# A change to a kernel

A Trainium2 kernel in raw Bass. Each change is traced through the code before it is run; then its result is given, and at the end why.

## The inputs

From the reference program:

~~~python
kernel_name = 'mk_xattn_seq_d4_seqx_r2_28bf42'
~~~

The reference program's inputs, by name, type and shape:

~~~text
x: float32 [4, 1024, 512]
ctx_2048: float32 [4, 64, 1024]
mask_S_fk1: float32 [1024]
mask_S_fk0: float32 [1024]
L0_xattn_wq: float32 [512, 512]
L0_xattn_wk: float32 [1024, 128]
L0_xattn_wv: float32 [1024, 128]
L0_xattn_wo: float32 [512, 512]
L0_xattn_norm_w: float32 [512]
L1_xattn_Wq: float32 [512, 1024]
L1_xattn_Wk: float32 [1024, 1024]
L1_xattn_Wv: float32 [1024, 1024]
L1_xattn_Wo: float32 [1024, 512]
L1_xattn_bo: float32 [512]
L1_xattn_token_indices_A: int32 [2]
L1_xattn_token_indices_B: int32 [2]
L2_xattn_wq: float32 [512, 512]
L2_xattn_wk: float32 [1024, 128]
L2_xattn_wv: float32 [1024, 128]
L2_xattn_wo: float32 [512, 512]
L2_xattn_norm_w: float32 [512]
L3_xattn_Wq: float32 [512, 1024]
L3_xattn_Wk: float32 [1024, 1024]
L3_xattn_Wv: float32 [1024, 1024]
L3_xattn_Wo: float32 [1024, 512]
L3_xattn_bo: float32 [512]
L3_xattn_token_indices_A: int32 [2]
L3_xattn_token_indices_B: int32 [2]
~~~

## The kernel

This version passes the check below. Parts that the changes do not touch are left out, as marked.

~~~python
from contextlib import ExitStack
import numpy as np
import concourse.bass as bass
from concourse import mybir
F32 = mybir.dt.float32
F32R = mybir.dt.float32r
I32 = mybir.dt.int32
ALU = mybir.AluOpType
ACT = mybir.ActivationFunctionType
AX_X = mybir.AxisListType.X
P = 128
BATCH = 4
TOKENS = 1024
D = 512
DC = D // P
KEYS = 64
CTX = 1024
CC = CTX // P
HEADS = 16
KVH = 4
HD_G = D // HEADS
HK = HEADS * KEYS
KC = HK // P
BLK = 512
NBLK = TOKENS // BLK
TT = BLK // P
HALF = 512
HH = HALF // KEYS
STEPS = 8
PAIRS = 2
ITS = PAIRS * BATCH
G_SCALE = float(np.float32(1.0) / np.sqrt(np.float32(HD_G)))
M_SCALE = 0.125
SUPPRESS = 20.0
EPS = 1e-5
AUX = TT * NBLK * KEYS + DC
def bass_cross_attention_stack(nc, xT, ctxT, wkvM, wkvG, wqG, woG, wqM, woM, normw, bo, masks, idx, xs):
    ctx = ExitStack()
    with ctx:
        def sb(name, shape, dt=F32):
            return ctx.enter_context(nc.sbuf_tensor(name, shape, dt))
        def sem(name):
            return ctx.enter_context(nc.semaphore(name))
        sFM = nc.dram_tensor("s_fm", (PAIRS, KC, DC, P, BATCH, P), F32, kind="Internal").ap()
        sFN = nc.dram_tensor("s_fn", (PAIRS, KC, BATCH // 2, 2, P, D), F32, kind="Internal").ap()
        sKG = nc.dram_tensor("s_kg", (PAIRS, P, 2, BATCH, KEYS), F32, kind="Internal").ap()
        sVG = nc.dram_tensor("s_vg", (PAIRS, BATCH, KEYS, P), F32, kind="Internal").ap()
        sAux = nc.dram_tensor("s_aux", (PAIRS, P, AUX), F32, kind="Internal").ap()
# ... lines 49 to 52 left out
        X = [sb(f"x{b}", [P, DC, BLK]) for b in range(NBLK)]
# ... lines 54 to 62 left out
        wqo = sb("wqo", [P, 2, DC, D], F32R)
        wraw = sb("wraw", [P, DC, D])
        ring = sb("ring", [P, 4, BLK])
        spare = sb("spare", [P, BLK])
        aux = sb("aux", [P, AUX])
# ... lines 68 to 80 left out
        def bank(name):
            return ctx.enter_context(nc.psum_tensor(name, [P, 512], F32))
        OB = [bank(f"OB{c}") for c in range(4)]
        TB = bank("TB")
        MX = bank("MX")
        SB = [bank(f"SB{i}") for i in range(2)]
        FB = [OB[2], OB[3], TB, MX]
        names = ("cx_hi cx_lo w_hi w_lo made taken g_hi kv_hi f_hi f_lo folded ev_a ev_d "
                 "ld_w ws_scaled ws_hi ws_lo c_in c_norm "
                 "c_made c_f c_eq c_m1 c_m2 c_m3 c_both c_sel c_scale bias_a bias_b aux_st zero idented ld_vg "
                 "ld_kg ld_x0 ld_x1 ld_aux stored0 stored1 scores copied biased maxed evac shifted "
                 "exped hsummed summed normed trans prodd pt_hi pt_lo mixed ot_hi ot_lo outd xnew xb_hi xb_lo_p xb_lo_d "
                 "qchunk qd q_hi q_lo x_hi x_lo x_sq rmsd sq_added powd invd fold_hi fa_lo fb_lo").split()
        S = {n: sem("s_" + n) for n in names}
        w_in = [sem(f"s_w_in{i}") for i in range(4)]
        f_in = [sem(f"s_f_in{i}") for i in range(4)]
        f_st = [sem(f"s_f_st{i}") for i in range(6)]
        wg_in = [sem(f"s_wg_in{i}") for i in range(4)]
        cx_in = [sem(f"s_cx_in{i}") for i in range(2)]
        g_st = [sem(f"s_g_st{i}") for i in range(PAIRS)]
        ld_ring = [sem(f"s_ld_ring{i}") for i in range(4)]
        block = ctx.enter_context(nc.Block())
        cx = prob[0][:, 0:2, :].rearrange("p a (b n) -> p (a b) n", n=BATCH * KEYS)
        w32 = [prob[1][:, s, :].rearrange("p (c m) -> p c m", c=CC) for s in range(4)]
        wG = X[0][:, :, :].rearrange("p a n -> p (a n)").rearrange("p (s c m) -> p s c m", s=2, c=CC)
        cxhl = xhl[:, :, :, :].rearrange("p s a (b n) -> p s (a b) n", n=BATCH * KEYS)
        flatN = foldN[:, :, :, :].rearrange("p s c n -> p (s c n)")
        whl = [flatN[:, i * 2048:(i + 1) * 2048].rearrange("p (s c m) -> p s c m", s=2, c=CC) for i in range(4)]
        f32 = [X[1][:, i, :] for i in range(4)]
        fhl = [pT[:, i, :, :] for i in range(2)]
        kv = [foldM[:, :, i, 0:BATCH * KEYS] for i in range(2)]
        stK = [xqhl[:, lp, 0, :].rearrange("p (s n) -> p s n", s=2) for lp in range(PAIRS)]
        stV = [pF[:, lp, 0:2 * P].rearrange("p (h n) -> p h n", h=2) for lp in range(PAIRS)]
        kG4 = kG[:, :, :].rearrange("p s (j n) -> p s j n", j=KVH)
        cst = sqsum[:, 0:64]
        idxi = small[:, 56:64].bitcast(I32)
        GROUP = 3
        MASKED = 2 * PAIRS * KC
        AFTER = 3
        EARLY = MASKED - STEPS
        ALL = PAIRS * GROUP + MASKED
        def g_step(lp, i):
            return i if lp == 0 else GROUP + (AFTER + i + 1) + i
        def m_step(n):
            return GROUP + n + min(max(n - AFTER, 0), GROUP)
        lower = prob[0][:, 0:2, :].rearrange("p a (o n) -> p (a o) n", n=BLK)
        upper = prob[0][:, 2:4, :].rearrange("p a (o n) -> p (a o) n", n=BLK)
        STAGES = (ring, lower, upper, X[0], wraw, X[1])
        HOME = ((0, 2, 4, 0, 2, 4, 0, 2) + (3, 1, 2) * 5 + (3,)
                + (4, 3, 4, 3, 4, 3, 5, 3))
        def staged(n):
            return STAGES[HOME[n]]
        def uses(n):
            return HOME[:n].count(HOME[n])
        def stores(home):
            return HOME.count(home)
        def own(n, i, r):
            if n // KC % 2 == 0:
                flat = staged(n)[:, 2 * i:2 * i + 2, :].rearrange("p o (b h k) -> p (o b) h k", b=BATCH, h=2)
                return flat[:, :, r, :], FB[2 * i + r][:, :].rearrange("p (ob k) -> p ob k", k=KEYS)
            return staged(n)[:, 2 * i + r, :], FB[2 * i + r][:, :]
        def t_bank(ph, t):
            return MX if t % 2 else TB
        def kg_part(it, r):
            src = sKG[it // BATCH].rearrange("(j d) s b k -> b d s j k", d=HD_G)[it % BATCH]
            return kG4[32 * r:32 * r + 32, :, :, KEYS * r:KEYS * (r + 1)].bitcast(F32), src
        def fold_part(i, part):
            if i < 8:
                return foldM[:, part, i % 4, (i // 4) * HALF:(i // 4 + 1) * HALF]
            return foldN[:, part, i - 8, :]
        @block.sync
        def _(sp):
            for h in range(2):
                sp.dma_start(cx[:, 4 * h:4 * h + 4], ctxT[:, 4 * h:4 * h + 4]).then_inc(cx_in[h], 16)
                sp.dma_start(wG[:, 0, 4 * h:4 * h + 4], wkvG[0, 0, :, 4 * h:4 * h + 4]).then_inc(wg_in[h], 16)
            for h in range(2):
                sp.dma_start(wG[:, 1, 4 * h:4 * h + 4], wkvG[0, 1, :, 4 * h:4 * h + 4]).then_inc(wg_in[2 + h], 16)
            def w_load(n):
                if n >= 4:
                    sp.wait_ge(S["w_lo"], n - 3)
                sp.dma_start(w32[n % 4], wkvM[n]).then_inc(w_in[n % 4], 16)
            def f_load(n):
                if n >= 4:
                    sp.wait_ge(S["f_lo"], n - 3)
                src = (wqM if n // KC % 2 == 0 else woM)[n // (2 * KC), n % KC]
                sp.dma_start(f32[n % 4], src).then_inc(f_in[n % 4], 16)
            def f_store(n):
                lp, t = n // (2 * KC), n % KC
                for i in range(2):
                    sp.wait_ge(S["ev_a"], 2 * n + i + 1)
                    sp.wait_ge(S["ev_d"], 2 * n + i + 1)
                    if n // KC % 2 == 0:
                        dst = sFM[lp, t, 2 * i:2 * i + 2].rearrange("o p b n -> p o (b n)")
                    else:
                        dst = sFN[lp, t, i].rearrange("r p d -> p r d")
                    sp.dma_start(dst, staged(n)[:, 2 * i:2 * i + 2, :]).then_inc(f_st[HOME[n]], 16)
            def g_store(lp, i):
                sp.wait_ge(S["taken"], g_step(lp, i) + 1)
                if i == 0:
                    sp.dma_start(sKG[lp].rearrange("p s b k -> p s (b k)"), stK[lp].bitcast(F32)).then_inc(g_st[lp], 16)
                else:
                    sp.dma_start(sVG[lp, 2 * (i - 1):2 * i].rearrange("b k n -> (b k) n"),
                                 stV[lp][:, i - 1]).then_inc(g_st[lp], 16)
            def kg_load(it):
                for r in range(4):
                    sp.dma_start(*kg_part(it, r)).then_inc(S["ld_kg"], 16)
            def vg_load(it):
                for a in range(2):
                    sp.dma_start(vG[64 * a:64 * a + 64, :], sVG[it // BATCH, it % BATCH]).then_inc(S["ld_vg"], 16)
            for n in range(4):
                w_load(n)
                if n < 2:
                    f_load(n)
            sp.dma_start(cst[:, 16:24], normw).then_inc(S["c_in"], 16)
            sp.dma_start(idxi[:, 0:4], idx[0].partition_broadcast(P)).then_inc(S["c_in"], 16)
            sp.dma_start(idxi[:, 4:8], idx[1].partition_broadcast(P)).then_inc(S["c_in"], 16)
            sp.dma_start(cst[:, 0:16], masks).then_inc(S["c_in"], 16)
            sp.dma_start(cst[:, 24:32], bo).then_inc(S["c_in"], 16)
            for n in range(4, MASKED + 9):
                if n < MASKED:
                    w_load(n)
                if n == 5:
                    for i in range(GROUP):
                        g_store(0, i)
                    for i in range(2):
                        for h in range(2):
                            sp.dma_start(wG[:, i, 4 * h:4 * h + 4], wkvG[1, i, :, 4 * h:4 * h + 4]).then_inc(wg_in[2 * i + h], 16)
                    f_load(2)
                    f_load(3)
                if 0 <= n - 12 < GROUP:
                    g_store(1, n - 12)
                if n >= 9:
                    f_store(n - 9)
                if n - 9 == MASKED - 3:
                    sp.wait_ge(f_st[4], 32 * stores(4))
                    sp.wait_ge(S["ws_lo"], DC)
                    sp.dma_start(wraw[:, :, :], woG[0]).then_inc(S["ld_w"], 16)
                    sp.wait_ge(g_st[0], 3 * 16)
                    vg_load(0)
                if 4 <= n - 3 < MASKED:
                    f_load(n - 3)
                if n == 16:
                    sp.wait_ge(f_st[4], 32 * 2)
                    sp.dma_start(wraw[:, :, :], wqG[0]).then_inc(S["ld_w"], 16)
                if n == 20:
                    sp.wait_ge(f_st[0], 32 * stores(0))
                if 20 <= n < 20 + DC:
                    sp.dma_start(ring[:, n - 20, :], xT[0, 0, :, n - 20, :]).then_inc(ld_ring[n - 20], 16)
                if n == MASKED:
                    for c in range(DC):
                        sp.wait_ge(S["x_lo"], c + 1)
                        sp.wait_ge(S["x_sq"], c + 1)
                        sp.dma_start(ring[:, c, :], xT[0, 1, :, c, :]).then_inc(ld_ring[c], 16)
            sp.wait_ge(f_st[3], 32 * stores(3))
            sp.dma_start(X[0][:, :, :], xT[0, 0]).then_inc(S["ld_x0"], 16)
            def body(it, lp, first, last):
                b = it - BATCH * lp
                nxt = (it + 1) // BATCH
                def x_of(blk):
                    return xs[it, blk] if lp else xT[it, blk]
                def ring_load(slot, src, *waits):
                    for name, count in waits:
                        sp.wait_ge(S[name], count)
                    sp.dma_start(ring[:, slot, :], src).then_inc(ld_ring[slot], 16)
                def half(hf, c):
                    return sFM[lp, 4 * hf:4 * hf + 4, c, :, b, :].rearrange("t p n -> p t n")
                def half_load(hf, c, *waits):
                    for name, count in waits:
                        sp.wait_ge(S[name], count)
                    sp.dma_start(ring[:, c, :].rearrange("p (t n) -> p t n", t=4), half(hf, c)).then_inc(ld_ring[c], 16)
                if not first:
                    sp.wait_ge(S["scores"], 32 * it - 16)
                    kg_load(it)
                    for c in range(DC):
                        ring_load(c, x_of(0)[:, c, :], ("fb_lo", 12 * it + c - 3))
                    vg_load(it)
                    sp.wait_ge(S["ws_lo"], 8 * it + 4)
                    sp.dma_start(wraw[:, :, :], woG[lp]).then_inc(S["ld_w"], 16)
                    for c in range(DC):
                        half_load(0, c, ("x_lo", 8 * it + c + 1), ("x_sq", 8 * it + c + 1))
# ... lines 261 to 272 left out
                if first:
                    sp.wait_ge(f_st[5], 32 * stores(5))
                else:
                    sp.wait_ge(S["stored1"], 16 * it)
# ... lines 277 to 282 left out
                if not last:
                    sp.wait_ge(S["ws_lo"], 8 * it + 8)
                    sp.dma_start(wraw[:, :, :], wqG[nxt]).then_inc(S["ld_w"], 16)
                for t in range(KC):
                    sp.wait_ge(S["fb_lo"], 12 * it + t + 1)
                    for r in range(2):
                        sp.dma_start(ring[64 * r:64 * r + 64, t % 4, :],
                                     sFN[lp, t, b // 2, r, 64 * (b % 2):64 * (b % 2) + 64, :]).then_inc(ld_ring[t % 4], 16)
            for it in range(ITS):
                body(it, it // BATCH, it == 0, it == ITS - 1)
# ... lines 293 to 295 left out
        def _(pe):
            def three(out, a_hi, a_lo, b_hi, b_lo, start, stop):
                pe.matmul(out, a_hi, b_hi, start=start, stop=False)
                pe.matmul(out, a_hi, b_lo, start=False, stop=False)
                return pe.matmul(out, a_lo, b_hi, start=False, stop=stop)
            pe.wait_ge(cx_in[0], 16)
            def g_made(lp, i):
                step = g_step(lp, i)
                if step >= 2:
                    pe.wait_ge(S["taken"], step - 1)
                for c in range(CC):
                    if i < 2 and c % 4 == 0:
# ... lines 308 to 316 left out
                last.then_inc(S["made"], 1)
            def m_made(n):
                step = m_step(n)
                pe.wait_ge(S["taken"], step - 1)
                if n == 0:
                    pe.wait_ge(S["cx_lo"], 2)
                if n == EARLY:
                    pe.wait_ge(S["q_lo"], 4)
                pe.wait_ge(S["w_lo"], n + 1)
                for c in range(CC):
                    last = three(OB[step % 2][:, 0:BATCH * KEYS], whl[n % 4][:, 0, c, :], whl[n % 4][:, 1, c, :],
                                 cxhl[:, 0, c, :], cxhl[:, 1, c, :], c == 0, c == CC - 1)
                last.then_inc(S["made"], 1)
            def folding(n):
                pe.wait_ge(S["taken"], m_step(n) + 1)
                pe.wait_ge(S["f_lo"], n + 1)
                w, x = fhl[n % 2], kv[n % 2]
                parts = ((0, 0), (0, 1), (1, 0))
                for i in range(2):
                    if n > 0:
                        pe.wait_ge(S["ev_a"], 2 * n + i - 1)
                        pe.wait_ge(S["ev_d"], 2 * n + i - 1)
                    for a in range(2 if n // KC % 2 == 0 else 1):
                        for m, (p, q) in enumerate(parts):
                            for r in range(2):
                                rows = slice(64 * r, 64 * r + 64)
                                if n // KC % 2 == 0:
                                    cut = slice((2 * i + a) * P, (2 * i + a + 1) * P)
                                    last = pe.matmul(FB[2 * i + r][:, 256 * a:256 * a + 256], w[rows, p, cut], x[rows, q, :],
                                                     start=(m == 0), stop=(m == 2))
                                else:
                                    last = pe.matmul(FB[2 * i + r][:, :], x[rows, p, i * P:(i + 1) * P], w[rows, q, :],
                                                     start=(m == 0), stop=(m == 2))
                    last.then_inc(S["folded"], 1)
            for i in range(GROUP):
                g_made(0, i)
            for n in range(EARLY):
                m_made(n)
                if n > 0:
                    folding(n - 1)
                if 0 <= n - AFTER < GROUP:
                    g_made(1, n - AFTER)
            folding(EARLY - 1)
            pe.wait_ge(S["idented"], 4)
            def q_bound(it, ph, first):
                k = 4 * it + ph
                a = 2 * it + ph
                for c in range(DC):
                    if ph == 1 and c in (1, 2):
                        transposes(it, 1, 2 * c - 2, first)
                        transposes(it, 1, 2 * c - 1, first)
                    elif ph == 1 and c == DC - 1:
                        mixing(it, 1, 0)
                    elif c == DC - 1 and not first:
                        transposes(it, 0, 0, first)
                        transposes(it, 0, 1, first)
                    if ph == 0:
                        pe.wait_ge(S["ws_lo"], 8 * it + c + 1)
                    pe.wait_ge(S["x_lo"], 4 * a + c + 1)
                    for j in range(4):
                        if c == 0 and first:
                            if j == 0:
                                pe.wait_ge(S["taken"], ALL if ph else ALL - STEPS)
                            elif j == 2:
                                pe.wait_ge(S["ev_a"], (2 * MASKED if ph else 2 * EARLY) - 1)
                            elif j == 3:
                                pe.wait_ge(S["ev_d"], (2 * MASKED if ph else 2 * EARLY) - 1)
                        elif c == 0:
                            pe.wait_ge(S["xnew"], 4 * (k - 2) + j + 1)
                        last = three(OB[j][:, :], wqo[:, 0, c, j * P:(j + 1) * P], wqo[:, 1, c, j * P:(j + 1) * P],
                                     xqhl[:, 0, c % 2, :], xqhl[:, 1, c % 2, :], c == 0, c == DC - 1)
                        if c == DC - 1:
                            last.then_inc(S["qd"], 1)
                    if c < DC - 1:
                        last.then_inc(S["qchunk"], 1)
                pe.wait_ge(S["sq_added"], 3 * a + 3)
                if ph == 1:
                    pe.wait_ge(S["copied"], 16 * it + 8)
                elif not first:
                    pe.wait_ge(S["biased"], 16 * it)
                for tt in range(TT):
                    last = pe.matmul(SB[1][:, tt:tt + 1], sqsum[:, tt * P:(tt + 1) * P], ones, start=True, stop=True)
                last.then_inc(S["qchunk"], 1)
            def transposes(it, ph, t, first, tail=False):
                k = 4 * it + ph
                pr = prob[(ph - 1) % 2]
                pe.wait_ge(S["normed"], 8 * (k - 1) + 4 * (t // 4) + 4)
                if first and ph == 1 and t < 2:
                    pe.wait_ge(S["ev_d" if t else "ev_a"], 2 * MASKED)
                elif ph == 0:
                    pe.wait_ge(S["pt_lo"], 16 * it - 8 + max(t - 1, 0))
# ... lines 408 to 421 left out
            def open_out(it, ph, c, tail=False):
                k = 4 * it + ph
                if ph < 2 and not tail:
                    pe.wait_ge(S["q_lo"], 4 * (2 * it + ph) + c + 1)
                else:
                    pe.wait_ge(S["xnew"], 4 * (k - 2) + c + 1)
# ... lines 428 to 440 left out
            def mixing(it, ph, m):
                k = 4 * it + ph
                pe.wait_ge(S["pt_hi"], 8 * (k - 1) + 4 * m + 4)
                if m == 0:
                    pe.wait_ge(S["ld_vg"], 32 * (it + 1))
                for i in range(4):
                    for a in range(2):
                        rows = slice(64 * a, 64 * a + 64)
                        g = 2 * m + a
                        last = pe.matmul(t_bank(ph, a)[32 * i:32 * i + 32, :], vG[rows, g * HD_G:(g + 1) * HD_G], pF[rows, i, :],
                                         start=True, stop=True)
                last.then_inc(S["mixed"], 1)
            def out_part(it, ph, j, part):
                a = 2 * it + ph - 1
                pe.wait_ge(S["ot_lo"], 4 * a + j + 1)
                if ph == 1 and part == 0:
                    pe.wait_ge(S["ws_lo"], 8 * it + 4 + j + 1)
                for c in (2 * part, 2 * part + 1):
                    if j == 0:
                        open_out(it, ph, c)
                    last = three(OB[c][:, :], wqo[:, 0, j, c * P:(c + 1) * P], wqo[:, 1, j, c * P:(c + 1) * P],
                                 oT[:, 0, j % 2, :], oT[:, 1, j % 2, :], j == 0, j == 3)
                    if j == 3:
                        last.then_inc(S["outd"], 1)
            def scores(it, ph, u, first):
                k = 4 * it + ph
                hf, tt = u // 4, u % 4
                if u >= 2 and ph < 2:
                    pe.wait_ge(S["copied"], 16 * it + 8 * ph + u - 1)
                elif u >= 2:
                    pe.wait_ge(S["biased"], 16 * it + 8 * (ph - 2) + u - 1)
                elif u == 1 and ph < 2:
                    pe.wait_ge(S["rmsd"], 2 * it + ph + 1)
                elif ph == 0 and not first:
                    pe.wait_ge(S["biased"], 16 * it - 1)
                elif ph in (1, 2):
                    pe.wait_ge(S["copied"], 16 * it + 8 * ph - 1 + u)
                elif ph == 3:
                    pe.wait_ge(S["biased"], 16 * it + 7 + u)
                out = SB[u % 2]
                tok = slice(tt * P, (tt + 1) * P)
                if ph < 2:
                    a = 2 * it + ph
                    if u == 0:
                        pe.wait_ge(S["ld_kg"], 64 * (it + 1))
                    for i in range(2):
                        j = 2 * hf + i
                        if tt == 0:
                            pe.wait_ge(S["q_lo"], 4 * a + j + 1)
                        last = three(out[:, i * 256:(i + 1) * 256], qT[:, 0, j, tok], qT[:, 1, j, tok],
                                     kG[:, 0, j * 256:(j + 1) * 256], kG[:, 1, j * 256:(j + 1) * 256], True, True)
                else:
                    e = 2 * it + ph - 2
                    for c in range(DC):
                        if u == 0:
                            if c == 2:
                                pe.wait_ge(S["xb_lo_d"], e + 1)
                            else:
                                pe.wait_ge(S["xb_lo_p"], 3 * e + min(c, 2) + 1)
                            pe.wait_ge(S["fa_lo"], 4 * it + c + 1)
                        if u == 4:
                            pe.wait_ge(S["fb_lo"], 12 * it + c + 1)
                        last = three(out[:, :], xhl[:, 0, c, tok], xhl[:, 1, c, tok],
                                     foldM[:, 0, c, hf * HALF:(hf + 1) * HALF], foldM[:, 1, c, hf * HALF:(hf + 1) * HALF],
                                     c == 0, c == DC - 1)
                last.then_inc(S["scores"], 1)
            def grouped_first(it):
                for u in range(STEPS):
                    scores(it, 0, u, True)
                    m_made(EARLY + u)
                    if u > 0:
                        folding(EARLY + u - 1)
                folding(MASKED - 1)
            def grouped_masked(it, tail=False):
                for u in range(STEPS):
                    if u % 2 == 0 and u > 0:
                        transposes(it, 0, u, False, tail)
                        transposes(it, 0, u + 1, False, tail)
                    if u > 0:
                        product(it, 0, u - 1, False, tail)
                    if not tail:
                        scores(it, 0, u, False)
                product(it, 0, KC - 1, False, tail)
            def grouped_grouped(it, first):
                scores(it, 1, 0, first)
                transposes(it, 1, 4, first)
                transposes(it, 1, 5, first)
                scores(it, 1, 1, first)
                out_part(it, 1, 0, 0)
                scores(it, 1, 2, first)
                transposes(it, 1, 6, first)
                transposes(it, 1, 7, first)
                out_part(it, 1, 0, 1)
                scores(it, 1, 3, first)
                out_part(it, 1, 1, 0)
                scores(it, 1, 4, first)
                out_part(it, 1, 1, 1)
                mixing(it, 1, 1)
# ... lines 539 to 585 left out
            def body(it, first):
                q_bound(it, 0, first)
                if first:
                    grouped_first(it)
                else:
                    grouped_masked(it)
                q_bound(it, 1, first)
                grouped_grouped(it, first)
                masked_grouped(it, first)
                masked_masked(it, first)
# ... lines 596 to 600 left out
        def _(act):
            def w_hi(n):
                act.wait_ge(w_in[n % 4], 16 * (n // 4 + 1))
                if n >= 4:
                    act.wait_ge(S["made"], m_step(n - 4) + 1)
                act.activation(whl[n % 4][:, 0], w32[n % 4], ACT.Copy).then_inc(S["w_hi"], 1)
            def f_hi(n):
                act.wait_ge(f_in[n % 4], 16 * (n // 4 + 1))
                if n >= 2:
                    act.wait_ge(S["folded"], 2 * (n - 1))
                act.activation(fhl[n % 2][:, 0, :], f32[n % 4], ACT.Copy).then_inc(S["f_hi"], 1)
            def kv_hi(n):
                act.wait_ge(S["made"], m_step(n) + 1)
                if n >= 2:
                    act.wait_ge(S["folded"], 2 * (n - 1))
                act.activation(kv[n % 2][:, 0, :], OB[m_step(n) % 2][:, 0:BATCH * KEYS], ACT.Copy).then_inc(S["kv_hi"], 1)
            def taken_out(n):
                for i in range(2):
                    act.wait_ge(S["folded"], 2 * n + i + 1)
                    if uses(n) and i == 0:
                        act.wait_ge(f_st[HOME[n]], 32 * uses(n))
                    if n == EARLY and i == 0:
                        act.wait_ge(S["ws_lo"], DC)
                    if HOME[n] == 5 and i == 0:
                        act.wait_ge(S["f_lo"], MASKED)
                    to, out = own(n, i, 0)
                    act.activation(to, out, ACT.Copy).then_inc(S["ev_a"], 1)
            def x_hi(it, ph, c, first):
                a = 2 * it + ph
                act.wait_ge(ld_ring[c], 16 * (8 * it + (ph + 1 if first else 2 * ph + 1)))
                if not (first and ph == 0 and c < 2):
                    act.wait_ge(S["qchunk"], 4 * a + c - 1)
                act.activation(xqhl[:, 0, c % 2, :], ring[:, c, :], ACT.Copy).then_inc(S["x_hi"], 1)
                if c >= 2:
                    act.wait_ge(S["sq_added"], 3 * a + 1)
                elif not (first and ph == 0):
                    act.wait_ge(S["sq_added"], 3 * a - 1 + c)
                act.activation(xsq[:, c % 2, :], ring[:, c, :], ACT.Square).then_inc(S["x_sq"], 1)
            def ws_hi(it, i):
                c = i % DC
                if i < DC:
                    act.wait_ge(S["ws_scaled"], 4 * it + c + 1)
                else:
                    if c == 0:
                        act.wait_ge(S["ld_w"], 32 * (it + 1))
                    if c < DC - 1:
                        act.wait_ge(S["qchunk"], 4 * (2 * it + 1) + c + 1)
                act.activation(wqo[:, 0, c, :], wraw[:, c, :], ACT.Copy).then_inc(S["ws_hi"], 1)
            def g_hi(lp):
                step = g_step(lp, 0)
                act.wait_ge(S["made"], step + 1)
                act.activation(stK[lp][:, 0], OB[step % 2][:, 0:BATCH * KEYS], ACT.Copy).then_inc(S["g_hi"], 1)
            for h in range(2):
                act.wait_ge(cx_in[h], 16)
                act.activation(cxhl[:, 0, 4 * h:4 * h + 4, :], cx[:, 4 * h:4 * h + 4, :], ACT.Copy).then_inc(S["cx_hi"], 1)
            for n in range(2):
                w_hi(n)
            g_hi(0)
            for n in range(2, 4):
                w_hi(n)
            f_hi(0)
            for n in range(EARLY):
                kv_hi(n)
                if n == AFTER:
                    g_hi(1)
                w_hi(n + 4)
                if n > 0:
                    taken_out(n - 1)
                f_hi(n + 1)
                if 17 <= n < 17 + DC:
                    ws_hi(0, n - 17)
                if 12 <= n < 16:
                    if n == 12:
                        act.wait_ge(S["zero"], 1)
                        act.wait_ge(g_st[0], 3 * 16)
                    act.dma_start(*kg_part(0, n - 12)).then_inc(S["ld_kg"], 16)
                if n == 20:
                    for i in range(PAIRS):
                        act.wait_ge(g_st[i], 3 * 16)
                    act.wait_ge(S["bias_b"], PAIRS)
                    x_hi(0, 0, 0, True)
                    x_hi(0, 0, 1, True)
            taken_out(EARLY - 1)
            def exp(it, ph, u):
                if ph < 2:
                    act.wait_ge(S["evac"], 8 * (2 * it + ph) + u + 1)
                else:
                    act.wait_ge(S["shifted"], 8 * (2 * it + ph - 2) + u + 1)
                own = prob[ph % 2][:, u % 4, (u // 4) * HALF:(u // 4 + 1) * HALF]
                if ph < 2:
                    if u == 0:
                        act.wait_ge(S["invd"], 2 * it + ph + 1)
                    act.activation(own, own, ACT.Exp, scale=inv[ph][:, u % 4:u % 4 + 1]).then_inc(S["exped"], 1)
                else:
                    act.activation(own, own, ACT.Exp).then_inc(S["exped"], 1)
            def q_hi(a):
                for j in range(4):
                    act.wait_ge(S["qd"], 4 * a + j + 1)
                    act.activation(qT[:, 0, j, :], OB[j][:, :], ACT.Copy).then_inc(S["q_hi"], 1)
            def copied(it, ph, u):
                act.wait_ge(S["scores"], 8 * (4 * it + ph) + u + 1)
                own = prob[ph][:, u % 4, (u // 4) * HALF:(u // 4 + 1) * HALF]
                act.activation(own.rearrange("p (i a k) -> p a i k", a=2, k=KEYS),
                               SB[u % 2][:, :].rearrange("p (a i k) -> p a i k", a=2, k=KEYS), ACT.Copy).then_inc(S["copied"], 1)
            def pt_hi(it, ph, t):
                act.wait_ge(S["trans"], 8 * (4 * it + ph - 1) + t + 1)
                if ph in (0, 3) and t in (3, 5, 7):
                    act.wait_ge(S["prodd"], 3 * (2 * it - (ph == 0)) + t // 2)
                to = pT[:, t % 2, 0, :] if ph in (0, 3) else pF[:, t % 4, :]
                act.activation(to, t_bank(ph, t)[:, :], ACT.Copy).then_inc(S["pt_hi"], 1)
            def ot_hi(a, j):
                act.wait_ge(S["mixed"], 2 * a + j // 2 + 1)
                act.activation(oT[:, 0, j % 2, :], t_bank(1, j)[:, :], ACT.Copy).then_inc(S["ot_hi"], 1)
            def part_hi(it, i, first):
                if i < 4:
                    act.wait_ge(ld_ring[i % 4], 16 * (8 * it + (3 if first else 2)))
                else:
                    act.wait_ge(ld_ring[i % 4], 16 * (8 * it + 2 * (1 + i // 4)))
                act.activation(fold_part(i, 0), ring[:, i % 4, :], ACT.Copy).then_inc(S["fold_hi"], 1)
            def xb_hi(it, ph, chunks=range(DC)):
                k = 4 * it + ph
                for c in chunks:
                    act.wait_ge(S["xnew"], 4 * (k - 1) + c + 1)
                    act.activation(xhl[:, 0, c, :], X[ph - 1][:, c, :], ACT.Copy).then_inc(S["xb_hi"], 1)
            def store(it, blk):
                act.wait_ge(S["xnew"], 16 * it + 4 * (3 + blk))
                act.dma_start(xs[it + BATCH, blk], X[blk][:, :, :]).then_inc(S[f"stored{blk}"], 16)
            def body(it, first, last):
                if not first:
                    x_hi(it, 0, 0, first)
                    x_hi(it, 0, 1, first)
                    exp(it - 1, 3, STEPS - 2)
                x_hi(it, 0, 2, first)
                if not first:
                    exp(it - 1, 3, STEPS - 1)
                x_hi(it, 0, 3, first)
                if not first:
                    pt_hi(it, 0, 0)
                    pt_hi(it, 0, 1)
                q_hi(2 * it)
                for u in range(STEPS):
                    if not first and u >= 2:
                        pt_hi(it, 0, u)
                    if not first and u == 1:
                        store(it - 1, 0)
                    if u == 6:
                        x_hi(it, 1, 0, first)
                        x_hi(it, 1, 1, first)
                    if first and u == 0:
                        act.wait_ge(f_st[1], 32 * stores(1))
                        act.wait_ge(f_st[2], 32 * stores(2))
                    copied(it, 0, u)
                    if u > 0:
                        exp(it, 0, u - 1)
                    if not first and u < 4:
                        part_hi(it, u, first)
                    if first:
                        kv_hi(EARLY + u)
                        if EARLY + u + 4 < MASKED:
                            w_hi(EARLY + u + 4)
                        if u > 0:
                            taken_out(EARLY + u - 1)
                        if EARLY + u + 1 < MASKED:
                            f_hi(EARLY + u + 1)
                exp(it, 0, STEPS - 1)
                if first:
                    taken_out(MASKED - 1)
                x_hi(it, 1, 2, first)
                pt_hi(it, 1, 0)
                pt_hi(it, 1, 1)
                ws_hi(it, DC)
                x_hi(it, 1, 3, first)
                pt_hi(it, 1, 2)
                pt_hi(it, 1, 3)
                ws_hi(it, DC + 1)
                ws_hi(it, DC + 2)
                if not first:
                    store(it - 1, 1)
                ot_hi(2 * it, 0)
                ot_hi(2 * it, 1)
                q_hi(2 * it + 1)
                copied(it, 1, 0)
                pt_hi(it, 1, 4)
                pt_hi(it, 1, 5)
                copied(it, 1, 1)
                ws_hi(it, DC + 3)
                exp(it, 1, 0)
                for u in range(2, STEPS):
                    if u == 5:
                        ot_hi(2 * it, 2)
# ... lines 791 to 833 left out
                for s in range(1, STEPS):
# ... lines 835 to 838 left out
                    if 2 <= s < 2 + DC and not last:
                        ws_hi(it + 1, s - 2)
                    if s >= 2:
                        exp(it, 3, s - 2)
# ... lines 843 to 855 left out
        def _(dve):
            def lo_part(out, psum, hi):
                return dve.tensor_tensor(out, psum, hi.bitcast(F32), ALU.subtract)
            dve.memset(gscale, G_SCALE).then_inc(S["idented"], 1)
            dve.memset(ones, 1.0).then_inc(S["idented"], 1)
            dve.memset(small[:, 12:16], -0.5).then_inc(S["idented"], 1)
            dve.memset(kG[:, :, :].bitcast(F32), 0.0).then_inc(S["zero"], 1)
            def w_lo(n):
                dve.wait_ge(S["w_hi"], n + 1)
                lo_part(whl[n % 4][:, 1], w32[n % 4], whl[n % 4][:, 0]).then_inc(S["w_lo"], 1)
            def f_lo(n):
                dve.wait_ge(S["f_hi"], n + 1)
                lo_part(fhl[n % 2][:, 1, :], f32[n % 4], fhl[n % 2][:, 0, :]).then_inc(S["f_lo"], 1)
            def g_out(lp, i):
                bank = OB[g_step(lp, i) % 2]
                if i == 0:
                    dve.wait_ge(S["g_hi"], lp + 1)
                    lo_part(stK[lp][:, 1], bank[:, 0:BATCH * KEYS], stK[lp][:, 0]).then_inc(S["taken"], 1)
                else:
                    dve.wait_ge(S["made"], g_step(lp, i) + 1)
                    dve.tensor_copy(stV[lp][:, i - 1], bank[:, 0:P]).then_inc(S["taken"], 1)
            def kv_lo(n):
                dve.wait_ge(S["kv_hi"], n + 1)
                lo_part(kv[n % 2][:, 1, :], OB[m_step(n) % 2][:, 0:BATCH * KEYS], kv[n % 2][:, 0, :]).then_inc(S["taken"], 1)
            def taken_out(n):
                for i in range(2):
                    dve.wait_ge(S["folded"], 2 * n + i + 1)
                    if uses(n) and i == 0:
                        dve.wait_ge(f_st[HOME[n]], 32 * uses(n))
                    if n == EARLY and i == 0:
                        dve.wait_ge(S["ws_lo"], DC)
                    to, out = own(n, i, 1)
                    dve.tensor_copy(to, out).then_inc(S["ev_d"], 1)
# ... lines 889 to 892 left out
            for n in range(2):
                w_lo(n)
            for i in range(GROUP):
                g_out(0, i)
            for n in range(2, 4):
                w_lo(n)
            f_lo(0)
            for n in range(EARLY):
                kv_lo(n)
                if 0 <= n - AFTER < GROUP:
                    g_out(1, n - AFTER)
                w_lo(n + 4)
                if n > 0:
                    taken_out(n - 1)
                f_lo(n + 1)
            taken_out(EARLY - 1)
            def pt_lo(it, ph, t):
                dve.wait_ge(S["pt_hi"], 8 * (4 * it + ph - 1) + t + 1)
                lo_part(pT[:, t % 2, 1, :], t_bank(ph, t)[:, :], pT[:, t % 2, 0, :]).then_inc(S["pt_lo"], 1)
            def ot_lo(a, j):
                dve.wait_ge(S["ot_hi"], 4 * a + j + 1)
                lo_part(oT[:, 1, j % 2, :], t_bank(1, j)[:, :], oT[:, 0, j % 2, :]).then_inc(S["ot_lo"], 1)
            def part_lo(it, i):
                dve.wait_ge(S["fold_hi"], 16 * it + i + 1)
                lo_part(fold_part(i, 1), ring[:, i % 4, :], fold_part(i, 0)).then_inc(S["fa_lo"], 1)
            def q_lo(it, ph):
                a = 2 * it + ph
                for j in range(4):
                    if j == 3:
                        dve.wait_ge(S["qchunk"], 4 * a + 4)
                        dve.tensor_scalar(inv[ph], SB[1][:, 0:TT], 1.0 / D, EPS, ALU.mult, ALU.add
                                          ).then_inc(S["rmsd"], 1)
                    dve.wait_ge(S["q_hi"], 4 * a + j + 1)
                    lo_part(qT[:, 1, j, :], OB[j][:, :], qT[:, 0, j, :]).then_inc(S["q_lo"], 1)
            def evac(it, ph, u, first):
# ... lines 928 to 930 left out
                if ph < 2:
# ... lines 932 to 936 left out
                    dve.reduce_max(hmax[u % 2], own, AX_X).then_inc(S["maxed"], 1)
                    return
                dve.wait_ge(S["scores"], 8 * k + u + 1)
                if ph == 2 and u == 0:
# ... lines 941 to 953 left out
            def sums(it, ph, u, first):
                k = 4 * it + ph
                dve.wait_ge(S["exped"], 8 * k + u + 1)
                own = prob[ph % 2][:, u % 4, (u // 4) * HALF:(u // 4 + 1) * HALF].rearrange("p (h k) -> p h k", k=KEYS)
                if not (first and ph == 0 and u < 2):
                    dve.wait_ge(S["summed"], 8 * k + u - 1)
                dve.reduce_sum(hsum[u % 2], own, AX_X).then_inc(S["hsummed"], 1)
                dve.wait_ge(S["hsummed"], 8 * k + u + 1)
                if not (first and ph == 0 and u < 2):
                    dve.wait_ge(S["normed"], 8 * k + u - 1)
                dve.reciprocal(rsum[u % 2], hsum[u % 2]).then_inc(S["summed"], 1)
            def xnew(it, ph, chunks=range(DC)):
                k = 4 * it + ph
                blk = (ph - 1) % 2
                for c in chunks:
                    dve.wait_ge(S["outd"], 4 * (k - 1) + c + 1)
                    if ph in (1, 2):
                        if c == 0:
                            dve.wait_ge(S[f"ld_x{blk}"], 16 * (it + 1))
                        dve.tensor_tensor(X[blk][:, c, :], OB[c][:, :], X[blk][:, c, :], ALU.add).then_inc(S["xnew"], 1)
                    else:
                        dve.scalar_tensor_tensor(out=X[blk][:, c, :], in0=OB[c][:, :], scalar=bout[:, c:c + 1],
                                                 in1=X[blk][:, c, :], op0=ALU.add, op1=ALU.add).then_inc(S["xnew"], 1)
            def xb_lo(it, ph):
                dve.wait_ge(S["xb_hi"], 4 * (2 * it + ph - 1) + 3)
                lo_part(xhl[:, 1, 2, :], X[ph - 1][:, 2, :], xhl[:, 0, 2, :]).then_inc(S["xb_lo_d"], 1)
            def body(it, first):
                if not first:
                    pt_lo(it, 0, 0)
                    pt_lo(it, 0, 1)
                q_lo(it, 0)
                for u in range(STEPS):
                    if not first and u >= 2:
                        pt_lo(it, 0, u)
                    if not first and u == STEPS - 1:
                        xnew(it, 0)
                    evac(it, 0, u, first)
                    if u > 0:
                        sums(it, 0, u - 1, first)
                    if not first and u < 4:
                        part_lo(it, u)
                    if first:
                        kv_lo(EARLY + u)
                        if EARLY + u + 4 < MASKED:
                            w_lo(EARLY + u + 4)
                        if u > 0:
                            taken_out(EARLY + u - 1)
                        if EARLY + u + 1 < MASKED:
                            f_lo(EARLY + u + 1)
                if first:
                    taken_out(MASKED - 1)
                sums(it, 0, STEPS - 1, first)
                ot_lo(2 * it, 0)
                ot_lo(2 * it, 1)
                q_lo(it, 1)
                evac(it, 1, 0, first)
                for u in range(1, STEPS):
                    if u == 5:
                        ot_lo(2 * it, 2)
                    evac(it, 1, u, first)
                    if u == 5:
                        ot_lo(2 * it, 3)
                    sums(it, 1, u - 1, first)
                    if first and 3 <= u < 3 + DC:
                        part_lo(it, u - 3)
                xnew(it, 1, (0, 1))
                sums(it, 1, STEPS - 1, first)
                xnew(it, 1, (2, 3))
                xb_lo(it, 1)
                ot_lo(2 * it + 1, 0)
                ot_lo(2 * it + 1, 1)
                evac(it, 2, 0, first)
                for s in range(2, STEPS):
                    if s == 5:
                        ot_lo(2 * it + 1, 2)
# ... lines 1029 to 1057 left out
        def _(pool):
# ... lines 1059 to 1065 left out
            def ws_scale(it, c, lp):
                if c == 0:
                    pool.wait_ge(S["ld_w"], 32 * it + 16)
                pool.tensor_tensor(wraw[:, c, :], wraw[:, c, :],
                                   norms[:, 4 * lp + c:4 * lp + c + 1].broadcast_to([P, D]), ALU.mult
                                   ).then_inc(S["ws_scaled"], 1)
            def ws_lo(it, i):
                c = i % DC
                pool.wait_ge(S["ws_hi"], 8 * it + i + 1)
                pool.tensor_tensor(wqo[:, 1, c, :], wraw[:, c, :], wqo[:, 0, c, :].bitcast(F32), ALU.subtract
                                   ).then_inc(S["ws_lo"], 1)
            keys = xsq[:, 0, 0:2 * KEYS].rearrange("p (w k) -> p w k", w=2)
# ... lines 1078 to 1136 left out
            def less_max(it, ph, u):
                own = prob[ph % 2][:, u % 4, (u // 4) * HALF:(u // 4 + 1) * HALF].rearrange("p (h k) -> p h k", k=KEYS)
                pool.wait_ge(S["maxed"], 8 * (4 * it + ph) + u + 1)
                pool.tensor_tensor(own, own, hmax[u % 2].unsqueeze(2).broadcast_to([P, HH, KEYS]), ALU.subtract
                                   ).then_inc(S["evac"], 1)
            def norm(it, ph, u):
                own = prob[ph % 2][:, u % 4, (u // 4) * HALF:(u // 4 + 1) * HALF].rearrange("p (h k) -> p h k", k=KEYS)
                pool.wait_ge(S["summed"], 8 * (4 * it + ph) + u + 1)
                pool.tensor_tensor(own, own, rsum[u % 2].unsqueeze(2).broadcast_to([P, HH, KEYS]), ALU.mult
                                   ).then_inc(S["normed"], 1)
            def x_lo(it, ph, c, first):
                a = 2 * it + ph
                pool.wait_ge(S["x_hi"], 4 * a + c + 1)
                if not (first and ph == 0 and c < 2):
                    pool.wait_ge(S["qchunk"], 4 * a + c - 1)
                pool.tensor_tensor(xqhl[:, 1, c % 2, :], ring[:, c, :], xqhl[:, 0, c % 2, :].bitcast(F32),
                                   ALU.subtract).then_inc(S["x_lo"], 1)
                if c == 0:
                    return
                pool.wait_ge(S["x_sq"], 4 * a + c + 1)
                if c == 1:
# ... lines 1158 to 1163 left out
            def part_lo(it, i):
                pool.wait_ge(S["fold_hi"], 16 * it + i + 1)
                pool.tensor_tensor(fold_part(i, 1), ring[:, i % 4, :], fold_part(i, 0).bitcast(F32), ALU.subtract
                                   ).then_inc(S["fb_lo"], 1)
            def xb_lo(it, ph):
                for c in (0, 1, 3):
                    pool.wait_ge(S["xb_hi"], 4 * (2 * it + ph - 1) + c + 1)
                    pool.tensor_tensor(xhl[:, 1, c, :], X[ph - 1][:, c, :], xhl[:, 0, c, :].bitcast(F32),
                                       ALU.subtract).then_inc(S["xb_lo_p"], 1)
            def inverse(it, ph):
                a = 2 * it + ph
                pool.wait_ge(S["rmsd"], a + 1)
                pool.tensor_tensor(inv[ph], inv[ph], mhalf, ALU.pow).then_inc(S["powd"], 1)
                pool.wait_ge(S["powd"], a + 2)
                pool.tensor_tensor(inv[ph], inv[ph], gscale, ALU.mult).then_inc(S["invd"], 1)
# ... lines 1179 to 1234 left out
def _chunked(w):
    return w.reshape(-1, P, w.shape[1]).transpose(1, 0, 2)
def kernel(**inputs):
    import numpy as _np
# ... lines 1239 to 1244 left out
    data = {
        "xT": h["x"].reshape(BATCH, NBLK, BLK, DC, P).transpose(0, 1, 4, 3, 2),
        "ctxT": h["ctx_2048"].reshape(BATCH * KEYS, CC, P).transpose(2, 1, 0),
        "wkvM": _np.concatenate([col_blocks(h[m + w]) for m in masked for w in ("Wk", "Wv")]),
        "wkvG": _np.stack([_np.stack([_chunked(h[g + w]) for w in ("wk", "wv")]) for g in grouped]),
        "wqG": _np.stack([_chunked(h[g + "wq"]) for g in grouped]),
        "woG": _np.stack([_chunked(h[g + "wo"]) for g in grouped]),
        "wqM": _np.stack([h[m + "Wq"].T.reshape(KC, P, D) for m in masked]),
# ... lines 1253 to 1260 left out
    for name, a in data.items():
        a = _np.ascontiguousarray(a)
        arrays[f"in_{name}_dram"] = a
        args.append(nc.dram_tensor(f"in_{name}_dram", a.shape, _mybir.dt.from_np(a.dtype), kind="ExternalInput").ap())
    shape = (ITS + BATCH, NBLK, P, DC, BLK)
    args.append(nc.dram_tensor("out_0_dram", shape, _mybir.dt.float32, kind="ExternalOutput").ap())
    bass_cross_attention_stack(nc, *args)
    r = _run(nc, [arrays], core_ids=[0])
    xs = r.results[0]["out_0_dram"]
    return _np.ascontiguousarray(xs[ITS:].transpose(0, 1, 4, 3, 2)).reshape(BATCH, TOKENS, D)
~~~

## The check

Each version is built for the chip and then run in the instruction-level simulator with its race detector on. The run must end, and the outputs must be finite and agree with the reference within bounds. A version can fail by a data race, a semaphore race, a deadlock, NaN or inf, wrong values, a read of memory that it has not written, or a refusal by the build. The simulator fills memory that was never written with NaN and refuses most reads of bytes that still belong to an earlier tile.

## Change 1, to the kernel above

~~~diff
--- before.py
+++ after.py
@@ -117,8 +117,11 @@
         GROUP = 3
         MASKED = 2 * PAIRS * KC
         AFTER = 3
-        EARLY = MASKED - STEPS
+        EARLY = MASKED - STEPS - 4
         ALL = PAIRS * GROUP + MASKED
+        def late(u):
+            first = EARLY + u + min(u, 4)
+            return range(first, first + (2 if u < 4 else 1))
         def g_step(lp, i):
             return i if lp == 0 else GROUP + (AFTER + i + 1) + i
         def m_step(n):
@@ -126,8 +129,7 @@
         lower = prob[0][:, 0:2, :].rearrange("p a (o n) -> p (a o) n", n=BLK)
         upper = prob[0][:, 2:4, :].rearrange("p a (o n) -> p (a o) n", n=BLK)
         STAGES = (ring, lower, upper, X[0], wraw, X[1])
-        HOME = ((0, 2, 4, 0, 2, 4, 0, 2) + (3, 1, 2) * 5 + (3,)
-                + (4, 3, 4, 3, 4, 3, 5, 3))
+        HOME = (0, 2, 4, 0, 2, 0) + (3, 1, 2) * 4 + (3, 1) + (4, 3) * 5 + (5, 3)
         def staged(n):
             return STAGES[HOME[n]]
         def uses(n):
@@ -197,6 +199,8 @@
             sp.dma_start(cst[:, 0:16], masks).then_inc(S["c_in"], 16)
             sp.dma_start(cst[:, 24:32], bo).then_inc(S["c_in"], 16)
             for n in range(4, MASKED + 9):
+                if n >= 9:
+                    f_store(n - 9)
                 if n < MASKED:
                     w_load(n)
                 if n == 5:
@@ -209,8 +213,6 @@
                     f_load(3)
                 if 0 <= n - 12 < GROUP:
                     g_store(1, n - 12)
-                if n >= 9:
-                    f_store(n - 9)
                 if n - 9 == MASKED - 3:
                     sp.wait_ge(f_st[4], 32 * stores(4))
                     sp.wait_ge(S["ws_lo"], DC)
@@ -219,13 +221,13 @@
                     vg_load(0)
                 if 4 <= n - 3 < MASKED:
                     f_load(n - 3)
+                if n == 13:
+                    sp.wait_ge(f_st[4], 32)
+                    sp.dma_start(wraw[:, :, :], wqG[0]).then_inc(S["ld_w"], 16)
                 if n == 16:
-                    sp.wait_ge(f_st[4], 32 * 2)
-                    sp.dma_start(wraw[:, :, :], wqG[0]).then_inc(S["ld_w"], 16)
-                if n == 20:
                     sp.wait_ge(f_st[0], 32 * stores(0))
-                if 20 <= n < 20 + DC:
-                    sp.dma_start(ring[:, n - 20, :], xT[0, 0, :, n - 20, :]).then_inc(ld_ring[n - 20], 16)
+                if 16 <= n < 16 + DC:
+                    sp.dma_start(ring[:, n - 16, :], xT[0, 0, :, n - 16, :]).then_inc(ld_ring[n - 16], 16)
                 if n == MASKED:
                     for c in range(DC):
                         sp.wait_ge(S["x_lo"], c + 1)
@@ -376,7 +378,7 @@
                     for j in range(4):
                         if c == 0 and first:
                             if j == 0:
-                                pe.wait_ge(S["taken"], ALL if ph else ALL - STEPS)
+                                pe.wait_ge(S["taken"], ALL if ph else ALL - MASKED + EARLY)
                             elif j == 2:
                                 pe.wait_ge(S["ev_a"], (2 * MASKED if ph else 2 * EARLY) - 1)
                             elif j == 3:
@@ -507,9 +509,10 @@
             def grouped_first(it):
                 for u in range(STEPS):
                     scores(it, 0, u, True)
-                    m_made(EARLY + u)
-                    if u > 0:
-                        folding(EARLY + u - 1)
+                    for n in late(u):
+                        m_made(n)
+                        if n > EARLY:
+                            folding(n - 1)
                 folding(MASKED - 1)
             def grouped_masked(it, tail=False):
                 for u in range(STEPS):
@@ -667,14 +670,14 @@
                 if n > 0:
                     taken_out(n - 1)
                 f_hi(n + 1)
-                if 17 <= n < 17 + DC:
-                    ws_hi(0, n - 17)
+                if 14 <= n < 14 + DC:
+                    ws_hi(0, n - 14)
                 if 12 <= n < 16:
                     if n == 12:
                         act.wait_ge(S["zero"], 1)
                         act.wait_ge(g_st[0], 3 * 16)
                     act.dma_start(*kg_part(0, n - 12)).then_inc(S["ld_kg"], 16)
-                if n == 20:
+                if n == 17:
                     for i in range(PAIRS):
                         act.wait_ge(g_st[i], 3 * 16)
                     act.wait_ge(S["bias_b"], PAIRS)
@@ -754,14 +757,14 @@
                         exp(it, 0, u - 1)
                     if not first and u < 4:
                         part_hi(it, u, first)
-                    if first:
-                        kv_hi(EARLY + u)
-                        if EARLY + u + 4 < MASKED:
-                            w_hi(EARLY + u + 4)
-                        if u > 0:
-                            taken_out(EARLY + u - 1)
-                        if EARLY + u + 1 < MASKED:
-                            f_hi(EARLY + u + 1)
+                    for n in late(u) if first else ():
+                        kv_hi(n)
+                        if n + 4 < MASKED:
+                            w_hi(n + 4)
+                        if n > EARLY:
+                            taken_out(n - 1)
+                        if n + 1 < MASKED:
+                            f_hi(n + 1)
                 exp(it, 0, STEPS - 1)
                 if first:
                     taken_out(MASKED - 1)
@@ -992,14 +995,14 @@
                         sums(it, 0, u - 1, first)
                     if not first and u < 4:
                         part_lo(it, u)
-                    if first:
-                        kv_lo(EARLY + u)
-                        if EARLY + u + 4 < MASKED:
-                            w_lo(EARLY + u + 4)
-                        if u > 0:
-                            taken_out(EARLY + u - 1)
-                        if EARLY + u + 1 < MASKED:
-                            f_lo(EARLY + u + 1)
+                    for n in late(u) if first else ():
+                        kv_lo(n)
+                        if n + 4 < MASKED:
+                            w_lo(n + 4)
+                        if n > EARLY:
+                            taken_out(n - 1)
+                        if n + 1 < MASKED:
+                            f_lo(n + 1)
                 if first:
                     taken_out(MASKED - 1)
                 sums(it, 0, STEPS - 1, first)
~~~

### Trace

1. The diff, hunk by hunk.
- `EARLY` goes from 24 to 20. `late(u)` yields the folds handled during step u.
- `HOME` is a new table placing folds in ring, lower, upper, X[0], wraw and X[1].
- SP: `f_store(n - 9)` moves ahead of `w_load(n)`.
- SP: the `wqG[0]` load into wraw moves from n=16 to n=13, waiting f_st[4] at 32. The ring loads of xT move from 20..23 to 16..19.
- PE: the `taken` bound in `q_bound` changes, and `grouped_first` loops over `late(u)`.
- ACT: `ws_hi` moves to n=14..17, `x_hi` to n=17, and the body loops over `late(u)`.
- DVE: the same loop for kv_lo, w_lo, taken_out and f_lo.

2. Coverage. MASKED is 32. `late(0)` = 20,21; `late(1)` = 22,23; `late(2)` = 24,25; `late(3)` = 26,27; `late(4)` to `late(7)` = 28, 29, 30, 31. Each fold 20..31 appears once. The early loop ends with w_hi(23) and f_hi(20), and late n=20 continues with w_hi(24) and f_hi(21). PE, ACT and DVE share the ranges.

3. `HOME` length: 6+12+2+10+2 = 32. Entries: 0,2,4,0,2,0 for n=0..5; 3,1,2 repeated for 6..17; 3,1 for 18,19; 4,3 alternating for 20..29; 5,3 for 30,31. Store totals: home 0 three, 1 five, 2 six, 3 eleven, 4 six, 5 one. `uses` and `stores` derive from the table, so their waits follow.

4. Does fold 6, now first in X[0], overwrite `wG`? The last reader is `g_made(1, 2)`, on PE at n=5. `folding(6)` is issued at n=7. `taken_out(6)` waits folded at 13. Matmuls complete in program order (the Trainium skill, TensorE page), so that count covers g_made(1,2). Closed by `act.wait_ge(S["folded"], 2 * n + i + 1)` and its DVE twin.

5. Does fold 7, now first in `lower`, overwrite `cx`? Both are prob[0][:, 0:2]. The printed reader is ACT's cx_hi, and `m_made(0)` waits cx_lo at 2 before fold 0. Folded for n=7 comes behind that and behind all six g_made calls. Part of g_made is left out, but PE order covers whatever it reads.

6. wraw. Fold 2 is the only early home-4 fold. f_store(2) runs at SP n=11. At n=13 the wait `f_st[4], 32` needs its two DMAs, and no other home-4 store is out. Fold 20 is both the next home-4 fold and EARLY, so `taken_out(20)` waits f_st[4] at 32 and `ws_lo` at DC on both engines. ws_lo follows ws_hi and ws_scale for each chunk, so wraw is dead by then. At n=38 SP waits 32*6 = 192, all six home-4 stores, before woG[0]. Fine.

7. ring. Home-0 folds are 0, 3 and 5; f_store(5) is issued at n=14. SP n=16 waits 96, then loads chunks 0..3 through n=19. The second ring load at n=32 waits x_lo and x_sq as before. ld_ring reaches 16 then 32, as x_hi expects.

8. ACT at n=17. Its x_hi writes xqhl, where stK sat, after waits for g_st[0] and g_st[1] at 48. g_store(1,i) runs at SP n=12..14 and needs taken at most g_step(1,2)+1 = 12. bias_b is also awaited. `ws_hi(0,0)` at n=14 needs ld_w, issued at SP n=13, which needs only stores already evacuated. ws_hi(0,3) still precedes x_hi(0,0,0), the old relative order. The Pool code for the bias is left out; no printed wait makes it depend on a later ACT step.

9. Can ACT hang at u=0? It waits f_st[1] at 160 and f_st[2] at 192 before `copied(0,0,0)`. The last such folds are 19 (home 1) and 17 (home 2). f_store(19) is at SP n=28. At that point w_lo stands at 24 and f_lo at 21, since DVE's `evac` is behind `copied`. SP n=27: w_load(27) waits w_lo at 24, exactly met; f_load(24) waits f_lo at 21, exactly met. SP n=28: f_store(19) now comes first and needs ev at 40, met by taken_out(19). Only afterwards does w_load(28) wait for 25. The moved store is what closes this; its count has no slack, but it is met.

10. Does the moved store create another cycle? f_store(n-9) needs taken_out(n-9), which follows at most w_hi(n-4) and f_hi(n-8). SP issued w_load(n-4) at iteration n-4, and the f_load of n-8 at iteration n-5. Both precede it.

11. q_bound entry. ALL = 38, so the bound is 38-32+20 = 26. m_step(19) = 25, so taken is 26 after fold 19, covering OB[0] and OB[1]. ev_a and ev_d at 39 cover OB[2] and OB[3] for fold 19, i=0. Correct.

12. Late trips on PE. u=0: scores, m_made(20) after q_lo 4 (so all OB banks of q are read), m_made(21) with step 27 waiting taken 26 (met), folding(20) waiting taken 27 and f_lo 21. DVE gives taken 27 in kv_lo(20) after ACT's kv_hi(20). ACT then does kv_hi(21) on made 28, w_hi(25), and taken_out(20) on folded 41. f_hi(22) waits folded 42. No PE wait needs a later step.

13. u=1: m_made(22), folding(21) waiting ev 41 and f_lo 22, m_made(23), folding(22). ACT's taken_out(22) waits f_st[4] at 64, needing f_store(20) at SP n=29. SP n=28 needs w_lo 25 and f_lo 22, both given in late(0). Generally taken_out(n) needs store n-2 at SP n+7; iteration n+6 needs w_lo n+3, and w(n+2) was split before. scores(2) waits copied 1, already met.

14. Tail. u=6 has fold 30, then f_hi(31). taken_out(30) runs at u=7, with ACT waiting f_lo at 32; DVE has itself issued f_lo(31) reading X[1] earlier, after f_hi(31). DVE and ACT write to different chunks: rows 2i and 2i+1 for this N fold. DVE's chunks 1 and 3 were last read by f_lo(29) and f_lo(31). At u=7 DVE's own wait on hsummed at 7 in `sums(0, 0, 6)` comes after f_lo(31) and ahead of kv_lo(31) and taken_out(30), so it covers those reads. No cycle.

15. Forecast. No fault was found. The riskiest points are ACT's wait on f_st[1] with SP's loads exactly at their bounds, closed by `f_store(n - 9)` preceding `w_load(n)`, and the earlier use of X[0], closed by PE order and the folded wait. The hidden Pool scratch buffers remain the residual doubt. The version should pass.

Verdict before the run: it passes the check (chance of passing: 85 in 100).

### Result

The version passed the check. It also gave the right result on a Trainium2 chip.

## Why change 1 passed

A near version deadlocked:

~~~text
DeadlockException: Deadlock detected!
simulate(): machine quiescent with 23 timeline(s) still parked — deadlock:
  core 0 I-11509: parked on SemWait { wait: SyncWait { sync_type: semaphore, id: 185, ant_name: Some("s_f_st1"), wait_mode: sem_ge_imm, wait_value: Some(160), wait_reg: None }, receive_overhead_ns: 4 }
  core 0 I-14379: parked on SemWait { wait: SyncWait { sync_type: semaphore, id: 141, ant_name: Some("s_copied"), wait_mode: sem_ge_imm, wait_value: Some(1), wait_reg: None }, receive_overhead_ns: 7 }
[cut]
~~~

From that version to this one:

~~~diff
--- before.py
+++ after.py
@@ -200,4 +200,6 @@
             sp.dma_start(cst[:, 24:32], bo).then_inc(S["c_in"], 16)
             for n in range(4, MASKED + 9):
+                if n >= 9:
+                    f_store(n - 9)
                 if n < MASKED:
                     w_load(n)
@@ -212,6 +214,4 @@
                 if 0 <= n - 12 < GROUP:
                     g_store(1, n - 12)
-                if n >= 9:
-                    f_store(n - 9)
                 if n - 9 == MASKED - 3:
                     sp.wait_ge(f_st[4], 32 * stores(4))
~~~

The tightest place is the handover into the first query block. Before `copied(0, 0, 0)`, ACT runs `act.wait_ge(f_st[1], 32 * stores(1))`, which is 160 and needs the store of fold 19. SP issues that store at n=28. With `EARLY` at 20, the early loop leaves w_lo at 24, while `w_load(28)` waits for 25. DVE supplies that only with `w_lo(24)` in `late(0)`. It waits there for ACT's `w_hi(24)`, which stands behind ACT's own f_st waits in program order. It also stands behind `evac(0, 0, 0)`, whose deciding lines are left out.

The passing version has `f_store(n - 9)` ahead of `w_load(n)`. The store needs only ev_a and ev_d at 40, given by `taken_out(19)`, the call `taken_out(EARLY - 1)` right after the early loop. Iteration 27 is still passable: `w_load(27)` needs exactly 24, and `f_load(24)` needs f_lo at exactly 21.

The near version puts the store behind `w_load(28)`. Its message shows one wait on s_f_st1 for 160 and another on s_copied for 1. These are likely ACT before `copied(0, 0, 0)` and DVE in its first `evac`. The list is cut, so SP's wait for w_lo is not seen. The ring closes as store, ACT, DVE, w_lo, SP.

In the earlier kernel the old order was safe. With `EARLY` at 24 and fold 22 as the last in home 2, `f_store(22)` stood behind `w_load(31)`. That waits for 28, which the early loop supplied. The rule comes from the code's program order and its counts.

The trace in hindsight. Step 9 decided it. It found `f_store(19)` at SP n=28, w_lo standing at 24, and the moved store ahead of the wait for 25, which is the ring that the near version closes; its cut message shows two waits that fit it. Steps 5, 8 and 9 touch left-out lines: `g_made`, the Pool bias code, and DVE's `evac` being behind `copied`. The s_copied wait in the message supports the last. The pass settles the doubt about hidden Pool scratch buffers as far as the check sees, and the chip run gave the right result too.

To carry over. When a change moves the boundary between an early loop and a later phase, recount every in-order queue at that boundary: each store that the later phase waits for must stand ahead, in its queue, of any load whose wait the later phase can satisfy only after it has waited for that store.
